# A change to a kernel

A Trainium2 kernel in raw Bass. Each change is traced through the code before it is run; then its result is given, and at the end why.

## The inputs

From the reference program:

~~~python
kernel_name = 'mk_dlrm_tower_d1_rec_r8_c9d72b'
~~~

The reference program's inputs, by name, type and shape:

~~~text
dense_ctx: float32 [1024, 16]
ids: int32 [1024, 39]
tbl_0: float32 [1000, 16]
tbl_1: float32 [1000, 16]
tbl_2: float32 [1250, 16]
tbl_3: float32 [125000, 16]
tbl_4: float32 [12500, 16]
tbl_5: float32 [1000, 16]
tbl_6: float32 [12500, 16]
tbl_7: float32 [1250, 16]
tbl_8: float32 [1000, 16]
tbl_9: float32 [1250, 16]
tbl_10: float32 [1250, 16]
tbl_11: float32 [1000, 16]
tbl_12: float32 [1000, 16]
tbl_13: float32 [125000, 16]
tbl_14: float32 [1000, 16]
tbl_15: float32 [1250, 16]
tbl_16: float32 [125000, 16]
tbl_17: float32 [1000, 16]
tbl_18: float32 [1250, 16]
tbl_19: float32 [125000, 16]
tbl_20: float32 [1000, 16]
tbl_21: float32 [12500, 16]
tbl_22: float32 [1000, 16]
tbl_23: float32 [1250, 16]
tbl_24: float32 [1250, 16]
tbl_25: float32 [12500, 16]
tbl_26: float32 [1250, 16]
tbl_27: float32 [125000, 16]
tbl_28: float32 [125000, 16]
tbl_29: float32 [125000, 16]
tbl_30: float32 [12500, 16]
tbl_31: float32 [1250, 16]
tbl_32: float32 [125000, 16]
tbl_33: float32 [125000, 16]
tbl_34: float32 [1000, 16]
tbl_35: float32 [1000, 16]
tbl_36: float32 [125000, 16]
tbl_37: float32 [1250, 16]
tbl_38: float32 [12500, 16]
W_top1: float32 [272, 512]
b_top1: float32 [512]
W_top2: float32 [512, 256]
b_top2: float32 [256]
W_top3: float32 [256, 1]
L0_rec_w0: float32 [1521, 128]
L0_rec_b0: float32 [128]
L0_rec_w1: float32 [4992, 128]
L0_rec_b1: float32 [128]
L0_rec_w2: float32 [4992, 128]
L0_rec_b2: float32 [128]
~~~

## The kernel

This version passes the check below.

~~~python
from contextlib import ExitStack
import numpy as np
import concourse.bass as bass
from concourse import mybir
ALU = mybir.AluOpType
ACT = mybir.ActivationFunctionType
F32 = mybir.dt.float32
F32R = mybir.dt.float32r
I32 = mybir.dt.int32
P = 128
F = 39
D = 16
S = 128
BATCH = 1024
POINTS = BATCH * D
BLOCK_SAMPLES = P // D
QBLOCKS = 4
QPOINTS = QBLOCKS * P
QUADS = POINTS // QPOINTS
QSAMPLES = QBLOCKS * BLOCK_SAMPLES
SEGQ = 8
SEGMENTS = QUADS // SEGQ
SEGB = SEGQ * QSAMPLES
DISTS = F // 2 + 1
DT = 3
TILES = -(-DISTS // DT)
ROWS = DT * F
LAST_ROWS = (DISTS - (TILES - 1) * DT) * F
GROUPS = 10
GW = 4 * S
FX = F + 1
RING = 5
PARTS = P // F
LROWS = PARTS * F
LOOKUPS = -(-QSAMPLES // PARTS)
H1, H2 = 512, 256
ACT_GROUPS = (0, 2, 4, 5, 7, 9)
DVE_GROUPS = {1: 0, 3: 2, 6: 5, 8: 7}
SLOT = {0: 0, 4: 1, 2: 2, 5: 3, 7: 4, 9: 5}
NA, ND, SLOTS = len(ACT_GROUPS), len(DVE_GROUPS), len(SLOT)
STORED = 16 * 2 * PARTS
CHAIN = 4
LOOKS = (range(0), range(0, 2), range(2, 8), range(8, LOOKUPS))
EARLY = 3
XD_AHEAD = QBLOCKS
def bass_dlrm_cin_tower(nc, t):
    with ExitStack() as ctx:
        def sb(name, shape, dt=F32):
            return ctx.enter_context(nc.sbuf_tensor(name, shape, dt))
        def psum(name, shape):
            return ctx.enter_context(nc.psum_tensor(name, shape, F32))
        def sem(name):
            return ctx.enter_context(nc.semaphore(name))
        ident = sb("ident", [P, P])
        mask = sb("mask", [P, BLOCK_SAMPLES])
        idx = sb("idx", [LROWS, QUADS * LOOKUPS], I32)
        idx_raw = sb("idx_raw", [LROWS, QUADS * LOOKUPS], I32)
        idx_now = sb("idx_now", [LROWS, LOOKUPS], I32)
        base = sb("base", [LROWS, 1])
        looked = sb("looked", [LROWS, LOOKUPS, D])
        fields = sb("fields", [ROWS, QPOINTS])
        pairs = sb("pairs", [P, TILES, QPOINTS])
        w0 = sb("w0", [ROWS, TILES, S])
        w0t = sb("w0t", [ROWS, TILES, S])
        w1h = sb("w1h", [P, F * S], F32R)
        w1l = sb("w1l", [P, F * S], F32R)
        w2 = sb("w2", [P, F, S])
        b0 = sb("b0", [P, 1])
        b2 = sb("b2", [P, 1])
        b2x = sb("b2x", [P, 1])
        x = sb("x", [P, QBLOCKS, FX])
        v32 = sb("v32", [P, QPOINTS])
        vh = sb("vh", [P, QPOINTS], F32R)
        vl = sb("vl", [P, QPOINTS], F32R)
        m = sb("m", [P, 2, SLOTS, GW])
        r = sb("r", [P, 2, SLOTS // 2, GW])
        y = sb("y", [P, 2, S])
        xd = sb("xd", [P, XD_AHEAD, FX, BLOCK_SAMPLES])
        g = sb("g", [P, FX, SEGB])
        z1 = sb("z1", [P, BATCH])
        z2 = sb("z2", [P, BATCH])
        bt1 = sb("bt1", [P, H1 // P])
        bt2 = sb("bt2", [P, H2 // P])
        wt3 = sb("wt3", [P, H2 // P])
        w1raw = g[:].rearrange("p i b -> p (i b)")[:, 0:F * S]
        idx_f = r[0:LROWS, 0, 0, 0:QUADS * LOOKUPS]
        wt1 = pairs[:, 0:2, :]
        wt2 = pairs[:, 2:4, :].rearrange("p a (c n) -> p (a c) n", n=H2)
        wt1d = pairs[0:D, 4, :]
        dense = pairs[0:D, 5:7, :]
        hidden = m[:].rearrange("p a c n -> p (a c) n")
        h1 = hidden[:, 0:8, :].rearrange("p (a f) n -> p a f n", a=2)
        h2 = hidden[:, 8:12, :].rearrange("p (a f) n -> p a f n", a=2)
        out_row = r[0:1, 0, 0:2, :]
        pt = psum("pt", [P, RING, GW])
        pv = psum("pv", [P, QPOINTS])
        pg = psum("pg", [P, GW])
        px = psum("px", [P, GW])
        pxt = px[:, 0:QBLOCKS * F].rearrange("p (c i) -> p c i", i=F)
        pz = px[:, SEGB:2 * SEGB]
        idx_in = sem("idx_in")
        consts_in = sem("consts_in")
        w0_in = sem("w0_in")
        w1_in = sem("w1_in")
        w2_in = sem("w2_in")
        mlp_in = sem("mlp_in")
        prep = sem("prep")
        idx_ready = sem("idx_ready")
        w0_ready = sem("w0_ready")
        w1h_ready = sem("w1h_ready")
        w1l_ready = sem("w1l_ready")
        b2_ready = sem("b2_ready")
        idx_staged = sem("idx_staged")
        looked_up = sem("looked_up")
        xt_stored = sem("xt_stored")
        fields_in = sem("fields_in")
        pairs_in = [sem(f"pairs_in{i}") for i in range(TILES)]
        pairs_ready = sem("pairs_ready")
        pairs_used = sem("pairs_used")
        xt_turned = sem("xt_turned")
        x_one = sem("x_one")
        x_ready = sem("x_ready")
        vh_ready = sem("vh_ready")
        v32_ready = sem("v32_ready")
        vl_ready = sem("vl_ready")
        t_ready = sem("t_ready")
        act_scaled = sem("act_scaled")
        dve_scaled = sem("dve_scaled")
        pool_added = sem("pool_added")
        chain = sem("chain")
        xd_ready = sem("xd_ready")
        g_made = sem("g_made")
        g_kept = sem("g_kept")
        l2_done = sem("l2_done")
        z_kept = sem("z_kept")
        z1_kept = sem("z1_kept")
        h_made = sem("h_made")
        h_kept = sem("h_kept")
        out_done = sem("out_done")
        xt_dram = t["xt"]
        block = ctx.enter_context(nc.Block())
        @block.sync
        def _(sp):
            sp.dma_start(idx_raw[:], t["ids"]).then_inc(idx_in, 16)
            sp.dma_start(base[:], t["base"]).then_inc(idx_in, 16)
            sp.dma_start(w0[:], t["w0"]).then_inc(w0_in, 16)
            sp.dma_start(w0t[:], t["w0t"]).then_inc(w0_in, 16)
            sp.dma_start(ident[:], t["ident"]).then_inc(consts_in, 16)
            sp.dma_start(mask[:], t["mask"]).then_inc(consts_in, 16)
            sp.dma_start(b0[:], t["b0"]).then_inc(consts_in, 16)
            sp.dma_start(b2[:], t["b2"]).then_inc(consts_in, 16)
            sp.dma_start(w1raw.rearrange("p (i s) -> p i s", s=S), t["w1"].rearrange("(i j) s -> j i s", j=S)).then_inc(w1_in, 16)
            for half in range(2):
                sp.dma_start(m[:, half, SLOT[GROUPS - 1], 3 * S:4 * S], t["b1"].partition_broadcast(P)).then_inc(consts_in, 16)
            def store(q):
                sp.wait_ge(looked_up, (q + 1) * (16 * LOOKUPS))
                for part in range(PARTS):
                    n = min(LOOKUPS, QSAMPLES - part * LOOKUPS)
                    src = looked[part * F:(part + 1) * F, 0:n, :].rearrange("f c d -> f (c d)")
                    for copy in range(2):
                        dst = xt_dram[copy * F:(copy + 1) * F, bass.ds(q * QPOINTS + part * (LOOKUPS * D), n * D)]
                        sp.dma_start(dst, src).then_inc(xt_stored, 16)
            def load(q):
                sp.wait_ge(xt_stored, (q + 1) * STORED)
                sp.wait_ge(pairs_ready, q * TILES + 1)
                sp.wait_ge(xt_turned, q + 1)
                cols = bass.ds(q * QPOINTS, QPOINTS)
                for rep in range(DT):
                    sp.dma_start(fields[rep * F:(rep + 1) * F, :], xt_dram[0:F, cols]).then_inc(fields_in, 16)
                for tile in range(TILES):
                    sp.wait_ge(pairs_used, q * TILES + tile + 1)
                    for kk in range(DT if tile < TILES - 1 else LAST_ROWS // F):
                        k = tile * DT + kk
                        sp.dma_start(pairs[kk * F:(kk + 1) * F, tile, :], xt_dram[k:k + F, cols]).then_inc(pairs_in[tile], 16)
            store(0)
            sp.dma_start(w2[:], t["w2"].rearrange("(i j) s -> j i s", j=S)).then_inc(w2_in, 16)
            sp.dma_start(bt1[:], t["bt1"]).then_inc(mlp_in, 16)
            sp.dma_start(bt2[:], t["bt2"]).then_inc(mlp_in, 16)
            sp.dma_start(wt3[:], t["wt3"]).then_inc(mlp_in, 16)
            with sp.Fori(0, QUADS - 1) as q:
                load(q)
                store(q + 1)
            load(QUADS - 1)
            sp.wait_ge(pairs_used, (QUADS + 1) * TILES)
            sp.dma_start(wt1, t["wt1"].rearrange("(c p) n -> p c n", p=P)).then_inc(mlp_in, 16)
            sp.dma_start(wt1d, t["wt1d"]).then_inc(mlp_in, 16)
            sp.dma_start(dense.rearrange("p a n -> p (a n)"), t["dense"]).then_inc(mlp_in, 16)
            sp.dma_start(wt2, t["wt2"].rearrange("(c p) n -> p c n", p=P)).then_inc(mlp_in, 16)
            sp.wait_ge(h_kept, 2 * (H1 + H2) // P + 2)
            sp.dma_start(t["out"], out_row.rearrange("p a n -> p (a n)")).then_inc(out_done, 16)
            sp.wait_ge(out_done, 16)
        @block.gpsimd
        def _(pool):
            pool.sem_inc(pool_added, 4)
            pool.wait_ge(idx_ready, 1)
            def stage(q, first=False):
                if not first:
                    pool.wait_ge(xt_stored, q * STORED)
                nc.gpsimd.tensor_copy(idx_now[:], idx[:, bass.ds(q * LOOKUPS, LOOKUPS)]).then_inc(idx_staged, 1)
            def lookups(which):
                for n in which:
                    nc.gpsimd.indirect_dma_start(
                        out=looked[:, n, :], out_offset=None, in_=t["tables"],
                        in_offset=bass.IndirectOffsetOnAxis(ap=idx_now[:, n:n + 1], axis=0),
                    ).then_inc(looked_up, 16)
            def diagonal(q, c):
                b = q * QBLOCKS + c
                pool.wait_ge(x_ready, q * 2 + (3 if c < 3 else 4))
                pool.wait_ge(g_made, b + 1)
                nc.gpsimd.tensor_tensor(
                    xd[:, c, :, :], x[:, c, :].unsqueeze(2).to_broadcast([P, FX, BLOCK_SAMPLES]),
                    mask[:].unsqueeze(1).to_broadcast([P, FX, BLOCK_SAMPLES]), ALU.mult).then_inc(xd_ready, 1)
            def add(q, c):
                par, b = c % 2, q * QBLOCKS + c
                pool.wait_ge(act_scaled, b * NA + NA + 4)
                pool.wait_ge(dve_scaled, b * ND + ND + 3)
                pool.wait_ge(chain, b * CHAIN + 2)
                nc.gpsimd.tensor_tensor(r[:, par, 0:2, :], m[:, par, 0:2, :], m[:, par, 2:4, :], ALU.add).then_inc(pool_added, 1)
                pool.wait_ge(pool_added, b * 2 + 5)
                nc.gpsimd.tensor_tensor(r[:, par, 0, :], r[:, par, 0, :], r[:, par, 1, :], ALU.add).then_inc(pool_added, 1)
            for q in range(3):
                stage(q, first=(q == 0))
                pool.wait_ge(idx_staged, q + 1)
                lookups(range(LOOKUPS))
            pool.wait_ge(consts_in, 96)
            pool.wait_ge(x_one, 1)
            def quad(q, look):
                for c in range(QBLOCKS):
                    diagonal(q, c)
                    if look and c == 1:
                        pool.wait_ge(idx_staged, q + 4)
                    add(q, c)
                    if look and c == 0:
                        stage(q + 3)
                    if look:
                        lookups(LOOKS[c])
            with pool.Fori(0, QUADS - 3) as q:
                quad(q, True)
            with pool.Fori(QUADS - 3, QUADS) as q:
                quad(q, False)
        @block.tensor
        def _(pe):
            pe.sem_inc(g_made, XD_AHEAD)
            pe.sem_inc(pairs_used, TILES)
            pe.sem_inc(xt_turned, 1)
            def layer0(q, between=None):
                pe.wait_ge(fields_in, (q + 1) * 16 * DT)
                pe.wait_ge(x_ready, q * 2 + 2)
                for c in range(QBLOCKS):
                    mm = pe.transpose(px[:, c * F:c * F + ROWS], fields[:, c * P:(c + 1) * P], ident[0:ROWS, 0:ROWS])
                mm.then_inc(xt_turned, 1)
                pe.wait_ge(v32_ready, q * 2 + 2)
                pe.wait_ge(vh_ready, q * 2 + 2)
                for tile in range(TILES):
                    if tile == 3 and between:
                        between()
                    rows = ROWS if tile < TILES - 1 else LAST_ROWS
                    pe.wait_ge(pairs_ready, q * TILES + tile + 2)
                    mm = pe.matmul(pv[:, :], w0[0:rows, tile, :], pairs[0:rows, tile, :],
                                   start=(tile == 0), stop=(tile == TILES - 1))
                    mm.then_inc(pairs_used, 1)
            def layer1(q, c, between=None):
                b = q * QBLOCKS + c
                pe.wait_ge(vh_ready, q * 2 + (3 if c < 3 else 4))
                pe.wait_ge(vl_ready, q * 2 + (1 if c < 3 else 2))
                pts = slice(c * P, (c + 1) * P)
                for n in range(GROUPS):
                    if n == RING and between:
                        between()
                    last = (n + RING) % GROUPS
                    before = b if n >= RING else b - 1
                    if last in ACT_GROUPS:
                        pe.wait_ge(act_scaled, before * NA + NA + ACT_GROUPS.index(last) + 1)
                    else:
                        pe.wait_ge(dve_scaled, before * ND + ND + list(DVE_GROUPS).index(last) + 1)
                    cols = slice(n * GW, min((n + 1) * GW, F * S))
                    w = cols.stop - cols.start
                    out = pt[:, n % RING, 0:w]
                    pe.matmul(out, vh[:, pts], w1h[:, cols], start=True, stop=False)
                    pe.matmul(out, vh[:, pts], w1l[:, cols], start=False, stop=False)
                    pe.matmul(out, vl[:, pts], w1h[:, cols], start=False, stop=True).then_inc(t_ready, 1)
            def gram(q, c):
                par, b = c % 2, q * QBLOCKS + c
                pe.wait_ge(chain, b * CHAIN + 3 * CHAIN)
                pe.wait_ge(xd_ready, b + 1)
                pe.wait_ge(g_kept, b + 1)
                pe.matmul(pg[:, 0:FX * BLOCK_SAMPLES], y[:, par, :],
                          xd[:, c, :, :].rearrange("p i b -> p (i b)"), start=True, stop=True).then_inc(g_made, 1)
            def layer2(seg):
                pe.wait_ge(w2_in, 16)
                pe.wait_ge(g_kept, (seg + 1) * (SEGQ * QBLOCKS) + 1)
                pe.wait_ge(z_kept, seg + 1)
                for i in range(F):
                    mm = pe.matmul(pz, w2[:, i, :], g[:, i, :], start=(i == 0), stop=(i == F - 1))
                mm.then_inc(l2_done, 1)
            def quad(q, more):
                layer1(q, 2, lambda: gram(q, 0))
                if more:
                    layer0(q + 1, lambda: gram(q, 1))
                    layer1(q, 3, lambda: gram(q, 2))
                    layer1(q + 1, 0)
                    layer1(q + 1, 1, lambda: gram(q, 3))
                else:
                    layer1(q, 3, lambda: gram(q, 1))
                    gram(q, 2)
                    gram(q, 3)
            pe.wait_ge(consts_in, 96)
            pe.wait_ge(w0_ready, 1)
            layer0(0)
            pe.wait_ge(w1h_ready, 1)
            pe.wait_ge(w1l_ready, 1)
            layer1(0, 0)
            layer1(0, 1)
            with pe.Fori(0, SEGMENTS - 1) as seg:
                with pe.Fori(0, SEGQ) as k:
                    quad(seg * SEGQ + k, True)
                layer2(seg)
            with pe.Fori(QUADS - SEGQ, QUADS - 1) as q:
                quad(q, True)
            quad(QUADS - 1, False)
            layer2(SEGMENTS - 1)
            pe.wait_ge(mlp_in, 7 * 16)
            pe.wait_ge(z_kept, SEGMENTS + 1)
            pe.wait_ge(z1_kept, SEGMENTS)
            for half in range(2):
                cols = slice(half * 512, (half + 1) * 512)
                for f in range(H1 // P):
                    out = pt[:, f, :]
                    fs = slice(f * P, (f + 1) * P)
                    if half:
                        pe.wait_ge(h_kept, f + 1)
                    pe.matmul(out, wt1[:, 0, fs], z1[:, cols], start=True, stop=False)
                    pe.matmul(out, wt1[:, 1, fs], z2[:, cols], start=False, stop=False)
                    pe.matmul(out, wt1d[:, fs], dense[:, half, :], start=False, stop=True).then_inc(h_made, 1)
            kept = 2 * H1 // P
            for half in range(2):
                for f in range(H2 // P):
                    pe.wait_ge(h_kept, kept)
                    out = pt[:, 2 * half + f, :]
                    for c in range(H1 // P):
                        mm = pe.matmul(out, wt2[:, c, f * P:(f + 1) * P], h1[:, half, c, :],
                                       start=(c == 0), stop=(c == H1 // P - 1))
                    mm.then_inc(h_made, 1)
            kept += 2 * H2 // P
            for half in range(2):
                pe.wait_ge(h_kept, kept)
                out = (pv if half else pg)[0:1, :]
                for c in range(H2 // P):
                    mm = pe.matmul(out, wt3[:, c:c + 1], h2[:, half, c, :], start=(c == 0), stop=(c == H2 // P - 1))
                mm.then_inc(h_made, 1)
        @block.scalar
        def _(act):
            act.sem_inc(act_scaled, NA)
            act.sem_inc(g_kept, 1)
            act.sem_inc(z_kept, 1)
            act.sem_inc(x_ready, 2)
            act.sem_inc(v32_ready, 2)
            act.sem_inc(vh_ready, 2)
            act.wait_ge(consts_in, 96)
            nc.scalar.activation(b2x[:], b2[:], ACT.Copy, scale=float(D)).then_inc(b2_ready, 1)
            act.wait_ge(w1_in, 16)
            nc.scalar.activation(w1h[:], w1raw, ACT.Copy).then_inc(w1h_ready, 1)
            def keep(q, part, first=False):
                blocks = slice(0, 3) if part == 0 else slice(3, 4)
                pts = slice(blocks.start * P, blocks.stop * P)
                before = q * QBLOCKS - (1 if part == 0 else 0)
                act.wait_ge(xt_turned, q + 2)
                if not first:
                    act.wait_ge(dve_scaled, before * ND + ND)
                    act.wait_ge(xd_ready, before)
                    act.wait_ge(act_scaled, before * NA + NA)
                nc.scalar.activation(x[:, blocks, 0:F], pxt[:, blocks, :], ACT.Copy).then_inc(x_ready, 1)
                act.wait_ge(pairs_used, (q + 2) * TILES)
                if not first:
                    act.wait_ge(t_ready, before * GROUPS)
                    act.wait_ge(vl_ready, q * 2)
                nc.scalar.activation(vh[:, pts], pv[:, pts], ACT.Identity, bias=b0[:, 0:1]).then_inc(vh_ready, 1)
                nc.scalar.activation(v32[:, pts], pv[:, pts], ACT.Identity, bias=b0[:, 0:1]).then_inc(v32_ready, 1)
            def scale(q, c):
                par, b = c % 2, q * QBLOCKS + c
                act.wait_ge(x_ready, q * 2 + (3 if c < 3 else 4))
                act.wait_ge(pool_added, b * 2 + 1)
                act.wait_ge(chain, b * CHAIN + 1)
                for n in ACT_GROUPS:
                    act.wait_ge(t_ready, b * GROUPS + n + 1)
                    fs = range(4 * n, min(4 * n + 4, F))
                    for i in fs:
                        s = slice((i % 4) * S, (i % 4 + 1) * S)
                        ins = nc.scalar.activation(m[:, par, SLOT[n], s], pt[:, n % RING, s], ACT.Copy, scale=x[:, c, i:i + 1])
                    ins.then_inc(act_scaled, 1)
            def keep_g(q, c, k):
                b = q * QBLOCKS + c
                act.wait_ge(g_made, b + XD_AHEAD + 1)
                nc.scalar.activation(g[:, :, bass.ds(k * QSAMPLES + c * BLOCK_SAMPLES, BLOCK_SAMPLES)],
                                     pg[:, 0:FX * BLOCK_SAMPLES].rearrange("p (i b) -> p i b", i=FX),
                                     ACT.Copy).then_inc(g_kept, 1)
            def quad(q, k, more):
                scale(q, 2)
                keep_g(q, 0, k)
                if more:
                    keep_g(q, 1, k)
                    keep(q + 1, 0)
                    scale(q, 3)
                    keep_g(q, 2, k)
                    keep(q + 1, 1)
                    scale(q + 1, 0)
                    scale(q + 1, 1)
                    keep_g(q, 3, k)
                else:
                    scale(q, 3)
                    keep_g(q, 1, k)
                    keep_g(q, 2, k)
                    keep_g(q, 3, k)
            def keep_z(seg):
                act.wait_ge(g_kept, (seg + 1) * (SEGQ * QBLOCKS) + 1)
                nc.scalar.activation(z1[:, bass.ds(seg * SEGB, SEGB)], g[:, F, :], ACT.Copy).then_inc(z1_kept, 1)
                act.wait_ge(l2_done, seg + 1)
                nc.scalar.activation(z2[:, bass.ds(seg * SEGB, SEGB)], pz, ACT.Identity, bias=b2x[:, 0:1]).then_inc(z_kept, 1)
            act.wait_ge(x_one, 1)
            keep(0, 0, first=True)
            keep(0, 1, first=True)
            act.wait_ge(b2_ready, 1)
            scale(0, 0)
            scale(0, 1)
            with act.Fori(0, SEGMENTS - 1) as seg:
                with act.Fori(0, SEGQ) as k:
                    quad(seg * SEGQ + k, k, True)
                keep_z(seg)
            with act.Fori(QUADS - SEGQ, QUADS - 1) as q:
                quad(q, q - (QUADS - SEGQ), True)
            quad(QUADS - 1, SEGQ - 1, False)
            keep_z(SEGMENTS - 1)
            act.wait_ge(mlp_in, 7 * 16)
            made = 0
            for layer, (hid, width, bias, bank) in enumerate(((h1, H1, bt1, 0), (h2, H2, bt2, 1))):
                for half in range(2):
                    for f in range(width // P):
                        made += 1
                        act.wait_ge(h_made, made)
                        src = pt[:, f if layer == 0 else 2 * half + f, :]
                        nc.scalar.activation(hid[:, half, f, :], src, ACT.Relu, bias=bias[:, f:f + 1]).then_inc(h_kept, 1)
            for half in range(2):
                act.wait_ge(h_made, made + 1 + half)
                nc.scalar.activation(out_row[:, half, :], (pv if half else pg)[0:1, :], ACT.Copy).then_inc(h_kept, 1)
        @block.vector
        def _(dve):
            dve.sem_inc(dve_scaled, ND)
            dve.sem_inc(chain, 2 * CHAIN)
            dve.sem_inc(pairs_ready, 1)
            nc.vector.memset(x[:, :, F:FX], 1.0).then_inc(x_one, 1)
            dve.wait_ge(idx_in, 32)
            nc.vector.tensor_copy(idx_f, idx_raw[:]).then_inc(prep, 1)
            dve.wait_ge(prep, 1)
            nc.vector.tensor_scalar(idx[:], idx_f, base[:, 0:1], None, ALU.add).then_inc(idx_ready, 1)
            dve.wait_ge(w0_in, 32)
            nc.vector.tensor_tensor(w0[:], w0[:], w0t[:], ALU.add).then_inc(w0_ready, 1)
            dve.wait_ge(w1h_ready, 1)
            nc.vector.tensor_tensor(w1l[:], w1raw, w1h[:].bitcast(F32), ALU.subtract).then_inc(w1l_ready, 1)
            def product(q, tile):
                n = DT if tile < TILES - 1 else LAST_ROWS // F
                dve.wait_ge(fields_in, (q + 1) * (16 * DT))
                dve.wait_ge(pairs_in[tile], (q + 1) * (16 * n))
                nc.vector.tensor_tensor(pairs[0:n * F, tile, :], pairs[0:n * F, tile, :], fields[0:n * F, :],
                                        ALU.mult).then_inc(pairs_ready, 1)
            def split(q, part):
                pts = slice(0, 3 * P) if part == 0 else slice(3 * P, 4 * P)
                dve.wait_ge(v32_ready, q * 2 + part + 3)
                nc.vector.tensor_tensor(vl[:, pts], v32[:, pts], vh[:, pts].bitcast(F32), ALU.subtract).then_inc(vl_ready, 1)
            def scale(q, c, j):
                par, b = c % 2, q * QBLOCKS + c
                n, onto = list(DVE_GROUPS.items())[j]
                if j == 0:
                    dve.wait_ge(x_ready, q * 2 + (3 if c < 3 else 4))
                dve.wait_ge(act_scaled, b * NA + NA + ACT_GROUPS.index(onto) + 1)
                dve.wait_ge(t_ready, b * GROUPS + n + 1)
                for i in range(4):
                    s = slice(i * S, (i + 1) * S)
                    ins = nc.vector.scalar_tensor_tensor(
                        out=m[:, par, SLOT[onto], s], in0=pt[:, n % RING, s], scalar=x[:, c, 4 * n + i:4 * n + i + 1],
                        in1=m[:, par, SLOT[onto], s], op0=ALU.mult, op1=ALU.add)
                ins.then_inc(dve_scaled, 1)
            def add(q, c, step):
                par, b = c % 2, q * QBLOCKS + c
                rr = r[:, par, :, :]
                if step == 0:
                    dve.wait_ge(act_scaled, b * NA + 2 * NA)
                    dve.wait_ge(dve_scaled, b * ND + 2 * ND)
                    out, a, o = rr[:, 2, :], m[:, par, 4, :], m[:, par, 5, :]
                elif step == 1:
                    dve.wait_ge(pool_added, b * 2 + 6)
                    dve.wait_ge(chain, b * CHAIN + 2 * CHAIN + step)
                    out, a, o = rr[:, 2, :], rr[:, 2, :], rr[:, 0, :]
                else:
                    dve.wait_ge(chain, b * CHAIN + 2 * CHAIN + step)
                if step == 2:
                    out, a, o = rr[:, 2, 0:2 * S], rr[:, 2, 0:2 * S], rr[:, 2, 2 * S:4 * S]
                if step == 3:
                    dve.wait_ge(g_made, b + XD_AHEAD - 1)
                    out, a, o = y[:, par, :], rr[:, 2, 0:S], rr[:, 2, S:2 * S]
                nc.vector.tensor_tensor(out, a, o, ALU.add).then_inc(chain, 1)
            def scale_and_add(q, c, q_before, c_before):
                for j in range(ND):
                    scale(q, c, j)
                    add(q_before, c_before, j)
            def quad(q, more, products):
                scale_and_add(q, 2, q, 1)
                if more:
                    for step in range(CHAIN):
                        add(q, 2, step)
                    for tile in range(EARLY if products else 0):
                        product(q + 2, tile)
                    split(q + 1, 0)
                    for j in range(ND):
                        scale(q, 3, j)
                        if products and EARLY + j < TILES:
                            product(q + 2, EARLY + j)
                    split(q + 1, 1)
                    scale_and_add(q + 1, 0, q, 3)
                    scale_and_add(q + 1, 1, q + 1, 0)
                else:
                    scale_and_add(q, 3, q, 2)
                    for step in range(CHAIN):
                        add(q, 3, step)
            for tile in range(TILES):
                product(0, tile)
            split(0, 0)
            split(0, 1)
            dve.wait_ge(consts_in, 96)
            for j in range(ND):
                scale(0, 0, j)
            for tile in range(TILES):
                product(1, tile)
            scale_and_add(0, 1, 0, 0)
            with dve.Fori(0, QUADS - 2) as q:
                quad(q, True, True)
            quad(QUADS - 2, True, False)
            quad(QUADS - 1, False, False)
def _pair_rows():
    direct = -np.ones((DT, F, TILES), np.int64)
    swapped = direct.copy()
    for k in range(DISTS):
        tile, kk = divmod(k, DT)
        for i in range(F):
            j = (i + k) % F
            direct[kk, i, tile] = i * F + j
            if k:
                swapped[kk, i, tile] = j * F + i
    return direct.reshape(ROWS, TILES), swapped.reshape(ROWS, TILES)
def kernel(**inputs):
    import concourse.bacc as _bacc
    from concourse.bass_utils import run_bass_kernel_spmd as _run
    def at(name):
        return np.asarray(inputs[name])
    tables = [at(f"tbl_{f}") for f in range(F)]
    starts = np.cumsum([0] + [tb.shape[0] for tb in tables[:-1]])
    assert starts[-1] + tables[-1].shape[0] < 1 << 24
    w0 = at("L0_rec_w0")
    w0x = np.concatenate([w0, np.zeros((1, S), w0.dtype)])
    direct, swapped = _pair_rows()
    ids = np.zeros((QUADS, PARTS * LOOKUPS, F), np.int32)
    ids[:, 0:QSAMPLES] = at("ids").reshape(QUADS, QSAMPLES, F)
    ids = ids.reshape(QUADS, PARTS, LOOKUPS, F).transpose(1, 3, 0, 2)
    arrays = {
        "tables": np.concatenate(tables),
        "ids": ids.reshape(LROWS, QUADS * LOOKUPS),
        "base": np.tile(starts, PARTS).astype(np.float32).reshape(LROWS, 1),
        "ident": np.eye(P, dtype=np.float32),
        "mask": np.repeat(np.eye(BLOCK_SAMPLES, dtype=np.float32), D, axis=0),
        "w0": w0x[direct],
        "w0t": w0x[swapped],
        "w1": at("L0_rec_w1"),
        "w2": at("L0_rec_w2"),
        "b0": at("L0_rec_b0").reshape(S, 1),
        "b1": at("L0_rec_b1").reshape(S),
        "b2": at("L0_rec_b2").reshape(S, 1),
        "dense": at("dense_ctx").T,
        "wt1": at("W_top1")[0:2 * S],
        "wt1d": at("W_top1")[2 * S:],
        "wt2": at("W_top2"),
        "wt3": at("W_top3").reshape(H2 // P, P).T,
        "bt1": at("b_top1").reshape(H1 // P, P).T,
        "bt2": at("b_top2").reshape(H2 // P, P).T,
    }
    arrays = {k: np.ascontiguousarray(a) for k, a in arrays.items()}
    nc = _bacc.Bacc("TRN2", target_bir_lowering=False, num_devices=1)
    t = {k: nc.dram_tensor(k + "_dram", a.shape, mybir.dt.from_np(a.dtype), kind="ExternalInput").ap()
         for k, a in arrays.items()}
    t["out"] = nc.dram_tensor("out_dram", (1, BATCH), F32, kind="ExternalOutput").ap()
    t["xt"] = nc.dram_tensor("xt_dram", (2 * F, POINTS), F32, kind="Internal").ap()
    bass_dlrm_cin_tower(nc, t)
    res = _run(nc, [{k + "_dram": a for k, a in arrays.items()}], core_ids=[0])
    return res.results[0]["out_dram"].reshape(BATCH, 1)
~~~

## The check

Each version is built for the chip and then run in the instruction-level simulator with its race detector on. The run must end, and the outputs must be finite and agree with the reference within bounds. A version can fail by a data race, a semaphore race, a deadlock, NaN or inf, wrong values, a read of memory that it has not written, or a refusal by the build. The simulator fills memory that was never written with NaN and refuses most reads of bytes that still belong to an earlier tile. The race detector takes semaphore waits and drains, with what follows from them, as order. Queue order serves between TensorE's matmuls and transposes, except in the row-tile case below; on another engine it does not order a compute instruction's write after an earlier compute instruction's read, whatever the distance. It also counts as data races, when nothing orders them, two engines on one PSUM bank and 32-partition quadrant, reads included; two matmuls from different row tiles of one tiling mode into one bank and quadrant; and two Pool instructions in which different Q7 cores both read or both write the same 16 partitions, the cores being counted from each operand's start partition. A wait on an engine's compute instruction covers its earlier compute instructions. Most reads of SBUF or PSUM bytes last written under another tensor's name are refused, padding included.

## Change 1, to the kernel above

~~~diff
--- before.py
+++ after.py
@@ -376,12 +376,13 @@
                     act.wait_ge(vl_ready, q * 2)
                 nc.scalar.activation(vh[:, pts], pv[:, pts], ACT.Identity, bias=b0[:, 0:1]).then_inc(vh_ready, 1)
                 nc.scalar.activation(v32[:, pts], pv[:, pts], ACT.Identity, bias=b0[:, 0:1]).then_inc(v32_ready, 1)
-            def scale(q, c):
+            def scale(q, c, groups=ACT_GROUPS):
                 par, b = c % 2, q * QBLOCKS + c
-                act.wait_ge(x_ready, q * 2 + (3 if c < 3 else 4))
-                act.wait_ge(pool_added, b * 2 + 1)
-                act.wait_ge(chain, b * CHAIN + 1)
-                for n in ACT_GROUPS:
+                if 0 in groups:
+                    act.wait_ge(x_ready, q * 2 + (3 if c < 3 else 4))
+                    act.wait_ge(pool_added, b * 2 + 1)
+                    act.wait_ge(chain, b * CHAIN + 1)
+                for n in groups:
                     act.wait_ge(t_ready, b * GROUPS + n + 1)
                     fs = range(4 * n, min(4 * n + 4, F))
                     for i in fs:
@@ -399,13 +400,14 @@
                 keep_g(q, 0, k)
                 if more:
                     keep_g(q, 1, k)
+                    scale(q, 3, ACT_GROUPS[0:2])
                     keep(q + 1, 0)
-                    scale(q, 3)
+                    scale(q, 3, ACT_GROUPS[2:])
                     keep_g(q, 2, k)
-                    keep(q + 1, 1)
                     scale(q + 1, 0)
                     scale(q + 1, 1)
                     keep_g(q, 3, k)
+                    keep(q + 1, 1)
                 else:
                     scale(q, 3)
                     keep_g(q, 1, k)
@@ -509,14 +511,15 @@
                         add(q, 2, step)
                     for tile in range(EARLY if products else 0):
                         product(q + 2, tile)
-                    split(q + 1, 0)
                     for j in range(ND):
                         scale(q, 3, j)
+                        if j == 1:
+                            split(q + 1, 0)
                         if products and EARLY + j < TILES:
                             product(q + 2, EARLY + j)
-                    split(q + 1, 1)
                     scale_and_add(q + 1, 0, q, 3)
                     scale_and_add(q + 1, 1, q + 1, 0)
+                    split(q + 1, 1)
                 else:
                     scale_and_add(q, 3, q, 2)
                     for step in range(CHAIN):
~~~

### Trace

1. The diff, hunk by hunk.
- ACT `scale` gains `groups=ACT_GROUPS`. The three waits (x_ready, pool_added, chain) run only if `0 in groups`. It touches m, pt and act_scaled.
- ACT `quad`, `more` branch: `scale(q, 3, ACT_GROUPS[0:2])` (groups 0, 2) precedes `keep(q + 1, 0)`, and groups 4, 5, 7, 9 follow it. `keep(q + 1, 1)` moves from before `scale(q + 1, 0)` to after `keep_g(q, 3, k)`. It touches px, pv, x, vh, v32, x_ready, vh_ready, v32_ready, g_kept.
- DVE `quad`: `split(q + 1, 0)` moves to after `scale(q, 3, 1)`, and `split(q + 1, 1)` to the end. It touches vl and vl_ready.

2. Split `scale`: does the second call lose needed waits? The first call, for the same block, executes the three waits earlier on the ACT queue, and their values only grow. Slot 0 is in `ACT_GROUPS[0:2]`, so the waits guard the first write of m. The per-group wait `t_ready >= b * GROUPS + n + 1` stays. act_scaled still rises in the order 0, 2, 4, 5, 7, 9, so the index arithmetic of the waiters holds.

3. Can groups 0 and 2 of (q,3) wait for ever ahead of `keep(q + 1, 0)`? PE runs layer1(q,2), layer0(q+1), layer1(q,3).
- layer0(q+1) waits `x_ready >= q' * 2 + 2` with q' = q+1, that is 2q+4. With the seed of 2, keep(q,1) brings 2q+4, and it ends the previous trip. For q=0 the value is 4, from keep(0,0) and keep(0,1).
- gram(q,1) inside it needs g_kept = 4q+2, given by keep_g(q,0), already issued on ACT, and the chain of (q,1), done in `scale_and_add(q, 2, q, 1)`.
- layer1(q,3) waits vh_ready 2q+4 and vl_ready 2q+2, both from the previous trip. Groups 0 to 4 wait for scalings of (q,2), which precede on both engines.
So groups 0 and 2 arrive without keep(q+1,0).

4. Then the rest of layer1(q,3). At n=5 comes gram(q,2): chain of (q,2) from the DVE adds before scale(q,3), and g_kept 4q+3 from keep_g(q,1). Group 9 waits on ACT's group 4, which follows keep(q+1,0). That keep waits xt_turned q+3 and pairs_used (q+3)*7, which is the end of layer0(q+1), plus scalings of (q,2), xd_ready 4q+3 from Pool's diagonal(q,2), `t_ready >= (4q+3)*10` and vl_ready 2q+2. All come earlier, so this closes.

5. DVE: scale(q,3,0) and scale(q,3,1) go onto slots of groups 0 and 2, whose act_scaled counts are now reached before keep(q+1,0). split(q+1,0) then waits v32_ready 2q+5, from keep(q+1,0). After it scale(q,3,2) waits group 5. No circle forms. layer1(q+1,0) needs vl_ready 2q+3, given by that split.

6. Is vl overwritten too early? split(q+1,0) writes columns 0 to 383. It follows v32 of keep(q+1,0), which waited t_ready through (q,2), and layer1(q,3) reads columns 384 to 511. split(q+1,1) writes the latter after keep(q+1,1), which waited `before * GROUPS` with before = 4q+4, that is (q,3) complete. Safe by those waits.

7. Does the late keep(q+1,1) starve anyone? Its consumers are layer1(q+1,3), layer0(q+2), Pool's diagonal(q+1,3) and scale(q+1,3), all in the next trip. Its own waits concern (q,3) and layer0(q+1), already past. x block 3 is still read by the Pool's diagonal(q,3), covered by `xd_ready >= 4q+4`. No deadlock.

8. Now the PSUM banks read by the moved keep. Within the quads pv is written again only by layer0(q+2), which waits x_ready 2q+6, v32_ready 2q+6 and vh_ready 2q+6, so pv is closed there. px holds two things: `pxt = px[:, 0:QBLOCKS * F]`, columns 0 to 155, and `pz = px[:, SEGB:2 * SEGB]`, with SEGB = 8*32 = 256, columns 256 to 511. px is [128, 512] fp32, 2048 bytes, one bank, all four quadrants. Who writes pz, and what does it wait for?

9. layer2(seg) runs on PE after the eighth quad of a segment. Its waits are `w2_in, 16`, `g_kept, (seg + 1) * (SEGQ * QBLOCKS) + 1` and `z_kept, seg + 1`. For seg=0: g_kept >= 33, seed 1 plus 32 keep_g, the last being keep_g(7,3); z_kept >= 1 is the seed. Neither x_ready nor vh_ready appears.

10. ACT in the quad with q=7, k=7 previously ran keep(8,1) before keep_g(7,3), so g_kept = 33 covered keep(8,1)'s read of pxt. Now the order is `keep_g(q, 3, k)` and then `keep(q + 1, 1)`. The g_kept increment to 33 therefore says nothing about the later `nc.scalar.activation(x[:, blocks, 0:F], pxt[:, blocks, :], ACT.Copy)`.

11. Is there another edge? PE's preceding work, layer1(8,1) with gram(7,3), needs vh_ready 2*8+3 = 19, which is part 0 of keep(8); part 1 gives 20. The first PE wait for 20 is in layer1(8,3) or layer0(9), both after layer2(0). In the other direction, keep(8,1) waits xt_turned, dve_scaled, xd_ready, act_scaled, pairs_used, t_ready and vl_ready, none incremented by layer2; `l2_done` is waited only in keep_z, after keep(8,1). So the ACT read of columns 117 to 155 and the PE write of columns 256 to 511 in the px bank have no order. The Trainium skill's PSUM page states that TensorE writing and ScalarE reading one bank and quadrant collide even at disjoint columns.

12. Other trips: the same occurs at q=15 and q=23 (segments 1 and 2). The last segment ends in quad(31, False), which has no keep, and there layer2(3) is clean. Values of x could otherwise be intact, since the columns are disjoint, so the order fault alone is the failure.

13. Weighing: deadlock, vl reuse, m slots and counts all close. The px bank conflict between keep(8,1) and layer2(0) holds on every schedule, because no semaphore path joins them. The forecast is that the race detector reports it at the end of segment 0, before any output is compared.

Verdict before the run: it fails with a data race (chance of passing: 4 in 100).

### Result

The version failed with a data race.

~~~text
PsumBankConflict: PSUM bank conflict (core 0): PE WRITE(px) and the earlier Activation READ(px) both use PSUM bank 7, partitions 0-31, and nothing orders them: the earlier instruction is Activation instruction #868 and engine PE is only synchronized with Activation instructions through #867.
Prior Instruction I-2240 : ACT Activation wait:S[act_scaled]>=R[Activation_tmp_2237] out=[dt.float32@x_set+120:[[160, 128], [1, 39]]] in=[dt.float32@px_set+117:[[512, 128], [1, 39]], 0, 1, 0] func=ActivationFunctionType.Copy  update:S[x_ready]++1
Current Instruction I-1199 :  PE Matmult wait:S[z_kept]>=R[PE_tmp_1191] out=[dt.float32@px_set+256:[[512, 128], [1, 256]]] in=[dt.float32@g_set:[[10240, 128], [1, 256]], dt.float32@w2_set:[[4992, 128], [1, 128]]] start_tensor_calc=True stop_tensor_calc=False tile_size=(128, 128) tile_position=(0, 0) 
~~~

## Trying a fix

Steps 10 and 11 found it: Activation #868, increment 20 of `x_ready`, is the px read of keep(8,1); PE is synchronized only through #867, keep_g(7,3). PE needs `x_ready` 20 before `layer2(seg)`, inside the loop only, since the last segment has no such keep.

~~~diff
--- before.py
+++ after.py
@@ -315,4 +315,5 @@
                 with pe.Fori(0, SEGQ) as k:
                     quad(seg * SEGQ + k, True)
+                pe.wait_ge(x_ready, (seg + 1) * (2 * SEGQ) + 4)
                 layer2(seg)
             with pe.Fori(QUADS - SEGQ, QUADS - 1) as q:
~~~

The wait values are 20, 36 and 52, exactly the counts after keep(8,1), keep(16,1) and keep(24,1). Those keeps need only work that PE issued before layer2, so no circle forms. The next increment follows layer0 of the next quad, hence the wait. keep_z precedes scale(8,2), for which layer1(8,2) waits before layer0(9) rewrites px. A second hidden fault is the remaining risk, and a small one. Chance of passing: 93 in 100.

The patched version passed the check.

The run confirms the missing order and that 20, 36 and 52 are all reached; no chip ran the patched version. The patch cures the fault. It adds only the order that the rule demands, `layer2` after the block-3 copy at three segment ends, and keeps the rest of the change. By the waits, moving that copy ahead of `keep_g(q, 3, k)` would also serve; that was not run. The forecast's "need only work that PE issued" is false: keep(8,1) also waits `dve_scaled`, `act_scaled`, `xd_ready` and `vl_ready`, other engines' work. No circle follows, because none of that work waits for layer2(0).

## Why change 1 failed

The deciding rule is in the check's text and in the message: two engines on one PSUM bank and quadrant need an order, reads included. The Trainium skill's PSUM page agrees: the two collide even at disjoint columns, with an error and mostly wrong reads.

Before the change `keep(q + 1, 1)` stood ahead of `keep_g(q, 3, k)`, so the g_kept wait in `layer2` covered its copy.

A chip is exposed whenever the two overlap, which is likely since one g_kept increment releases PE just before the copy; not run.

The trace in hindsight. The forecast was right. Steps 9 to 11 decided it.

Step 7 is false in its list of consumers, "all in the next trip": `split(q + 1, 1)` waits v32_ready 2q+6 at the end of the same trip. No circle follows, because keep(q+1,1) needs nothing from that split.

Step 12 is false in "could otherwise be intact, since the columns are disjoint": the PSUM page measures wrong data for colliding reads at disjoint columns too.

The deadlock doubts of steps 3 to 5 rest on the waits and agree with the patched version, which keeps the changed order and ran to its end. No step used left-out lines.

To carry over. When a PSUM access is moved later past an instruction whose semaphore another engine waits on, list every tensor view in that bank and check that each access by another engine to the same bank and quadrant, reads included, is still ordered with the moved one, even when the columns are disjoint.
